# Splitting the adjacency loads of pairs 10 to 17 into per-unit halves, with their own landing semaphores

A Trainium2 kernel in raw Bass, reviewed for correctness before it was run.

## The reference

~~~python
import numpy as np
import jax
import jax.numpy as jnp
def _softmax(x, axis=-1):
    return jax.nn.softmax(x, axis=axis)
def _gelu(x):
    return jax.nn.gelu(x, approximate=True)
def _silu(x):
    return jax.nn.silu(x)
def _sigmoid(x):
    return jax.nn.sigmoid(x)
def _layernorm(x, axis=-1, eps=1e-05):
    m = jnp.mean(x, axis=axis, keepdims=True)
    v = jnp.var(x, axis=axis, keepdims=True)
    return (x - m) / jnp.sqrt(v + eps)
def _scatter_add(tgt, idx, src, axis=0):
    return tgt.at[idx].add(src)
def _segment_sum(src, seg, n):
    return jax.ops.segment_sum(src, seg, n)
kernel_name = 'mk_adj_preln_d1_adj_r2_0b76ef'
def setup_inputs(seed: int=0):
    np.random.seed(seed)
    _w = jnp.asarray
    def _rec_inputs():
        import jax
        import jax.numpy as jnp
        _gk = jax.random.key(seed)
        x = -0.0005207 + 1.001 * jax.random.normal(jax.random.fold_in(_gk, 1), (4096, 128), jnp.float32)
        _w = (1.0 + jnp.arange(4096, dtype=jnp.float32)) ** (-0.5)
        _w = _w / _w.mean()
        _pij = jnp.clip(0.00195312 * _w[:, None] * _w[None, :], 0.0, 1.0)
        _a = jax.random.uniform(jax.random.fold_in(_gk, 2), (4096, 4096)) < _pij
        adj = _a.astype(jnp.int32)
        return (x, adj)
    x, adj = _rec_inputs()
    def _L0_gnn_setup():
        import jax, jax.numpy as jnp
        import numpy as np
        N, IN_DIM, OUT_DIM = (4096, 128, 128)
        NEG_INF = -1000000000.0
        key = jax.random.key(seed)
        k1, k2, k3, k4 = jax.random.split(key, 4)
        X = jax.random.normal(k1, (N, IN_DIM), dtype=jnp.float32)
        A = jax.random.randint(k2, (N, N), 0, 2).astype(jnp.int32)
        W_fc = jax.random.normal(k3, (IN_DIM, OUT_DIM), dtype=jnp.float32) * (1.0 / np.sqrt(IN_DIM))
        b_fc = jnp.zeros((OUT_DIM,), dtype=jnp.float32)
        w_att = jax.random.normal(k4, (2 * OUT_DIM,), dtype=jnp.float32) * (1.0 / np.sqrt(2 * OUT_DIM))
        b_att = jnp.zeros((), dtype=jnp.float32)
        return {'X': X, 'A': A, 'W_fc': W_fc, 'b_fc': b_fc, 'w_att': w_att, 'b_att': b_att}
    _L0_gnn_all = _L0_gnn_setup()
    _L0_gnn_in = {k: v for k, v in _L0_gnn_all.items() if k in ('W_fc', 'b_fc', 'w_att', 'b_att')}
    del _L0_gnn_all
    return {'x': x, 'adj': adj, 'L0_gnn_W_fc': _L0_gnn_in['W_fc'], 'L0_gnn_b_fc': _L0_gnn_in['b_fc'], 'L0_gnn_w_att': _L0_gnn_in['w_att'], 'L0_gnn_b_att': _L0_gnn_in['b_att']}
def reference(x, adj, L0_gnn_W_fc, L0_gnn_b_fc, L0_gnn_w_att, L0_gnn_b_att):
    import jax
    import jax.numpy as jnp
    def _L0_gnn_ref(X, A, W_fc, b_fc, w_att, b_att):
        import jax, jax.numpy as jnp
        import numpy as np
        N, IN_DIM, OUT_DIM = (4096, 128, 128)
        NEG_INF = -1000000000.0
        H = X @ W_fc + b_fc
        d = H.shape[1]
        s_src = H @ w_att[:d]
        s_dst = H @ w_att[d:]
        scores = s_src[:, None] + s_dst[None, :] + b_att
        scores = jnp.where(A > 0, scores, jnp.float32(NEG_INF))
        alpha = jax.nn.softmax(scores, axis=1)
        return alpha @ H
    h = jnp.maximum(_layernorm(x, axis=-1), 0.0)
    x = x + _L0_gnn_ref(h, adj, L0_gnn_W_fc, L0_gnn_b_fc, L0_gnn_w_att, L0_gnn_b_att)
    return x
_drawn_inputs = setup_inputs
def setup_inputs(seed=0):
    import zlib
    import numpy as np
    out = dict(_drawn_inputs(seed))
    spreads = {'L0_gnn_b_fc': (0.0, 0.1)}
    factors = {}
    for name, (base, spread) in spreads.items():
        noise = np.random.default_rng([zlib.crc32(name.encode()), seed]).standard_normal(out[name].shape)
        drawn = base * np.exp(spread * noise) if base else spread * noise
        out[name] = jnp.asarray(drawn.astype(out[name].dtype))
    for name, factor in factors.items():
        out[name] = (out[name] * factor).astype(out[name].dtype)
    return out
~~~

## The kernel before

This version passed the check below.

Parts that the change does not touch are left out, as marked.

~~~python
from contextlib import ExitStack
import concourse.bass as bass
from concourse import mybir
P = 128
BLOCK = 512
ALU = mybir.AluOpType
ACT = mybir.ActivationFunctionType
BF16 = mybir.dt.bfloat16
F32 = mybir.dt.float32
F32R = mybir.dt.float32r
I32 = mybir.dt.int32
AX_X = mybir.AxisListType.X
RMAX = bass.bass_isa.ReduceOp.max
NEG_INF = -1.0e9
EPS = 1.0e-5
TINY = 1.0e-30
MAX_SPREAD = 60.0
LOWEST_SCORE = -9.0e8
HALF_NORM = 5.7
HIGH_BITS = -4096
STEEP = 1000.0
GROUPS = [(0, 4), (4, 3), (7, 1)]
RING = 4
MASKS = 6
STAGES = [(0, 4), (4, 8), (8, 16), (16, 32)]
SPANS = [(0, 8), (8, 16), (16, 32)]
def units_of(tiles):
    out = []
    for g, (_, width) in enumerate(GROUPS):
        step = 4 if width == 1 else 1
        out += [(g, t, step) for t in range(0, tiles, step)]
    return out
def gnn_kernel(nc, x, adj_0, adj_1, adj_2, adj, w_fc, w_fc_t_and_a, b_a_b_att, out):
    N, D = x.shape
    T = N // P
    BLOCKS = N // BLOCK
    PER = BLOCK // P
    CHUNKS = T // PER
    STAGE_OF = [next(k for k, (t0, t1) in enumerate(STAGES) if t0 <= t < t1) for t in range(T)]
    adj_g = [adj_0, adj_1, adj_2]
    UNITS = units_of(T)
    FIRST = [min(n for n, u in enumerate(UNITS) if u[0] == g) for g in range(len(GROUPS))]
    COUNT = [sum(u[0] == g for u in UNITS) for g in range(len(GROUPS))]
    LAST = len(UNITS) - 1
    LAST_PAIR = LAST // 2
    LAST_GROUP = len(GROUPS) - 1
    SPLITS = [(0, 1), (1, 2), (2, 4)] + [(t, t + PER) for t in range(PER, T, PER)]
    assert D == P and all(c % 4 == 0 for c in COUNT)
    def split_of(t):
        return next(i for i, (t0, t1) in enumerate(SPLITS) if t0 <= t < t1)
    SHARED = [n for n, u in enumerate(UNITS) if 20 <= n < LAST and n - FIRST[u[0]] >= 4]
    def shared_before(n):
        return sum(m < n for m in SHARED)
    def banks_before(g):
        return sum(w for _, w in GROUPS[:g])
    def fours_before(g):
        return FIRST[g] // 4
    with ExitStack() as ctx:
        def sb(name, shape, dt):
            return ctx.enter_context(nc.sbuf_tensor(name, shape, dt))
        def sem(name):
            return ctx.enter_context(nc.semaphore(name))
        ring = sb("ring", [P, RING, 8 * BLOCK], I32)
        mask = sb("mask", [P, MASKS, 4 * BLOCK], F32R)
        mask_16 = mask[:].rearrange("p m n -> p (m n)").bitcast(BF16).rearrange("p (m n two) -> p m n two", m=MASKS, two=2)
        x_sb = sb("x_sb", [P, T, D], F32)
        relu = sb("relu", [P, T, D], F32)
        high = sb("high", [P, T, D], F32R)
        low = sb("low", [P, T, D], F32R)
        weighted = sb("weighted", [P, 2, PER * D], F32)
        high_bits = sb("high_bits", [P, 2, PER * D], I32)
        row_sum = weighted[:, 0, :].rearrange("p (t d) -> p t d", t=PER)
        ones_over_n = weighted[:, 1, 0:P]
        sums_T = sb("sums_T", [P, 4, BLOCK], F32)
        den_rows = sb("den_rows", [P, BLOCK], F32)
        w_cols = sb("w_cols", [P, T, 32], BF16)
        pick = sb("pick", [P, 4], F32)
        half_steep = sb("half_steep", [P, 1], F32)
        ones_col = sb("ones_col", [P, 1], F32)
        w_sb = sb("w_sb", [P, D], F32)
        w_T_and_a = sb("w_T_and_a", [P, D + 2], F32)
        w_T = w_T_and_a[:, 0:D]
        a_cols = w_T_and_a[:, D:D + 2]
        a_wide = sb("a_wide", [P, 2, P], F32)
        v_rows = sb("v_rows", [P, 2, D], F32)
        product = sb("product", [P, D], F32)
        line = sb("line", [1, 3 * D + 1], F32)
        lines = sb("lines", [P, 3 * D + 1], F32)
        b_row = lines[:, 0:D]
        a_row = lines[:, D:3 * D].rearrange("p (c d) -> p c d", c=2)
        b_att_col = lines[:, 3 * D:3 * D + 1]
        ident = sb("ident", [P, P], F32)
        ones_row = sb("ones_row", [1, P], F32)
        mean_wide = sb("mean_wide", [P, P], F32)
        mean_H = sb("mean_H", [P, D], F32)
        stats = sb("stats", [P, T, 6], F32)
        neg_mean = sb("neg_mean", [P, T], F32)
        mean_diff = sb("mean_diff", [P, T], F32)
        var = sb("var", [P, T], F32)
        rstd = sb("rstd", [P, T], F32)
        minus_half_var = sb("minus_half_var", [P, T], F32)
        newton = sb("newton", [P, T], F32)
        seed = sb("seed", [P, T], I32)
        d_dot = sb("d_dot", [P, T], F32)
        d_raw = sb("d_raw", [P, T], F32)
        w_j = sb("w_j", [P, T], F32)
        w_rest = sb("w_rest", [P, T], F32)
        w_over_std = sb("w_over_std", [P, T], F32)
        dst_square = sb("dst_square", [P, 1], F32)
        minus_bound = sb("minus_bound", [P, 1], F32)
        den = sb("den", [P, 16], F32)
        is_empty = sb("is_empty", [P, len(GROUPS), 16], F32)
        inv_den = sb("inv_den", [P, 16], F32)
        neg_min = sb("neg_min", [P, 1], F32)
        neg_min_all = sb("neg_min_all", [P, 1], F32)
        ab_prod = a_wide[:]
        b_logits = sb("b_logits", [P, 2], F32)
        v_square = sb("v_square", [P, 1], F32)
        fits = sb("fits", [P, 2], F32)
        flag = sb("flag", [P, 1], I32)
        wide = ring[:].rearrange("p r n -> p (r n)")[:, 0:4 * N].rearrange("p (b j) -> p b j", j=N)
        gen_adj = wide[:, 0, :]
        gen_d = wide[:, 1, :].bitcast(F32)
        gen_score = wide[:, 2, :].bitcast(F32)
        gen_prob = wide[:, 3, :].bitcast(F32)
        d_logit = sb("d_logit", [P, T], F32)
        s_logit = sb("s_logit", [P, T], F32)
        gen_x = mean_wide
        gen_sums_T = sums_T[:, 0, 0:P]
        gen_neg_max = sb("gen_neg_max", [P, 1], F32)
        gen_sum = sb("gen_sum", [P, 1], F32)
        gen_inv_sum = sb("gen_inv_sum", [P, 1], F32)
        d_scratch = nc.dram_tensor("d_scratch", [P, T], F32)
        bank = ctx.enter_context(nc.psum_tensor("bank", [P, 8, BLOCK], F32))
        DEN_BANK, OUT_BANK, SMALL_BANK = 4, 5, 7
        ps_v = bank[:, 5, 0:2 * D]
        ps_lines = bank[:, 6, 0:3 * D + 1]
        ps_mean = bank[:, 7, P:2 * P]
        ps_mean_H = bank[:, 7, 2 * P:3 * P]
        ps_transposed = [bank[:, i, :] for i in range(2)]
        ps_gen_sums = bank[:, 2, 0:P]
        ps_gen = bank[:, 3, 0:D]
        w_T_and_a_landed = sem("w_T_and_a_landed")
        w_landed = sem("w_landed")
        line_landed = sem("line_landed")
        x_landed = [sem(f"x_landed{k}") for k in range(len(STAGES))]
        first_landed = [sem(f"first_landed{i}") for i in range(2)]
        pair_landed = [sem(f"pair_landed{c}") for c in range(RING)]
        next_to_last_landed = sem("next_to_last_landed")
        last_landed = [sem(f"last_landed{i}") for i in range(4)]
        cleared = sem("cleared")
        half_steep_ready = sem("half_steep_ready")
        ones_ready = sem("ones_ready")
        pick_set = sem("pick_set")
        constants_ready = sem("constants_ready")
        a_wide_ready = sem("a_wide_ready")
        v_in_psum = sem("v_in_psum")
        vector_chain = sem("vector_chain")
        pool_chain = sem("pool_chain")
        means_ready = sem("means_ready")
        late_means_ready = sem("late_means_ready")
        squares_ready = sem("squares_ready")
        relu_ready = sem("relu_ready")
        v_rows_ready = sem("v_rows_ready")
        lines_in_psum = sem("lines_in_psum")
        lines_ready = sem("lines_ready")
        d_ready = sem("d_ready")
        w_ready = sem("w_ready")
        w_over_std_ready = sem("w_over_std_ready")
        w_cols_ready = sem("w_cols_ready")
        weighted_ready = sem("weighted_ready")
        high_bits_ready = sem("high_bits_ready")
        high_ready = sem("high_ready")
        low_ready = sem("low_ready")
        masks_ready = sem("masks_ready")
        last_blocks_ready = sem("last_blocks_ready")
        last_masks_ready = sem("last_masks_ready")
        sums_done = sem("sums_done")
        sums_copied = sem("sums_copied")
        fours_done = sem("fours_done")
        den_rows_ready = sem("den_rows_ready")
        den_in_psum = sem("den_in_psum")
        den_read = sem("den_read")
        products_done = sem("products_done")
        results_ready = sem("results_ready")
        last_results_ready = sem("last_results_ready")
        row_sum_ready = sem("row_sum_ready")
        mean_in_psum = sem("mean_in_psum")
        mean_wide_ready = sem("mean_wide_ready")
        mean_H_in_psum = sem("mean_H_in_psum")
        neg_min_ready = sem("neg_min_ready")
        neg_min_all_ready = sem("neg_min_all_ready")
        path_chosen = sem("path_chosen")
        out_stored = sem("out_stored")
        gen_d_ready = sem("gen_d_ready")
        gen_d_stored = sem("gen_d_stored")
        gen_d_landed = sem("gen_d_landed")
        gen_rows_landed = sem("gen_rows_landed")
        gen_tile_free = sem("gen_tile_free")
        gen_setup = sem("gen_setup")
        gen_relu_ready = sem("gen_relu_ready")
        gen_chain = sem("gen_chain")
        gen_scores_ready = sem("gen_scores_ready")
        gen_probs_ready = sem("gen_probs_ready")
        gen_transposed = sem("gen_transposed")
        gen_probs_T_ready = sem("gen_probs_T_ready")
        gen_products = sem("gen_products")
        gen_sums_T_ready = sem("gen_sums_T_ready")
        gen_out_in_psum = sem("gen_out_in_psum")
        gen_result_ready = sem("gen_result_ready")
        gen_out_stored = sem("gen_out_stored")
        x_v = x.rearrange("(p t) d -> p t d", p=P)
        out_v = out.rearrange("(p t) d -> p t d", p=P)
        adj_v = adj.rearrange("(p t) j -> p t j", p=P)
        def unit_landed(engine, n):
            pair = n // 2
            if pair == 0:
                engine.wait_ge(first_landed[n], 16)
            elif n == LAST - 1:
                engine.wait_ge(next_to_last_landed, 16)
            else:
                engine.wait_ge(pair_landed[pair % RING], 16 * (pair // RING + (pair % RING > 0)))
        block = ctx.enter_context(nc.Block())
        @block.sync
        def _(sp):
            def slot_free(pair):
                after = 2 * (pair - RING) + 2
                sp.wait_ge(masks_ready, after)
                if shared_before(after) > 0:
                    sp.wait_ge(last_blocks_ready, shared_before(after))
            def load_x(k):
                tiles = slice(*STAGES[k])
                sp.dma_start(x_sb[:, tiles, :], x_v[:, tiles, :]).then_inc(x_landed[k], 16)
            load_x(0)
            load_x(1)
            for i in range(2):
                half = slice(i * 4 * BLOCK, (i + 1) * 4 * BLOCK)
                sp.dma_start(ring[:, 0, half], adj_g[0][0][:, half]).then_inc(first_landed[i], 16)
            load_x(2)
            for pair in range(1, LAST_PAIR):
                g, t0, step = UNITS[2 * pair]
                cols = 2 * step * GROUPS[g][1] * BLOCK
                if pair >= RING:
                    slot_free(pair)
                sp.dma_start(ring[:, pair % RING, 0:cols], adj_g[g][t0 // (2 * step)]).then_inc(pair_landed[pair % RING], 16)
                if pair == 2:
                    load_x(3)
            slot_free(LAST_PAIR)
            sp.dma_start(ring[:, LAST_PAIR % RING, 0:4 * BLOCK], adj_g[2][3][:, 0:4 * BLOCK]).then_inc(next_to_last_landed, 16)
            for i in range(PER):
                cols = slice((PER + i) * BLOCK, (PER + i + 1) * BLOCK)
                sp.dma_start(ring[:, LAST_PAIR % RING, cols], adj_g[2][3][:, cols]).then_inc(last_landed[i], 16)
            for k in range(BLOCKS - 1):
                sp.wait_ge(results_ready, k + 1)
                rows = slice(k * PER, (k + 1) * PER)
                sp.dma_start(out_v[:, rows, :], x_sb[:, rows, :]).then_inc(out_stored, 16)
            for m in range(1, PER, 2):
                row = (BLOCKS - 1) * PER + m
                sp.wait_ge(last_results_ready, m + 1)
                sp.dma_start(out_v[:, row, :], x_sb[:, row, :]).then_inc(out_stored, 16)
            sp.wait_ge(path_chosen, 1)
            general = sp.value_load(flag[0:1, 0:1], min_val=0, max_val=1)
            with sp.If(general != 0):
                sp.wait_ge(gen_d_ready, 1)
                sp.dma_start(d_scratch.ap(), d_logit[:]).then_inc(gen_d_stored, 16)
                sp.wait_ge(gen_d_stored, 16)
                sp.dma_start(gen_d, d_scratch.ap().rearrange("p t -> (p t)").partition_broadcast(P)).then_inc(gen_d_landed, 16)
                sp.wait_ge(out_stored, 16 * (BLOCKS - 1 + PER))
                with sp.Fori(0, T) as s:
                    sp.wait_ge(gen_tile_free, s + 1)
                    sp.dma_start(gen_adj, adj_v[:, bass.ds(s, 1), :].rearrange("p o j -> p (o j)")).then_inc(gen_rows_landed, 16)
                    sp.dma_start(gen_x[:], x_v[:, bass.ds(s, 1), :].rearrange("p o d -> p (o d)")).then_inc(gen_rows_landed, 16)
                    sp.wait_ge(gen_result_ready, s + 1)
                    sp.dma_start(out_v[:, bass.ds(s, 1), :].rearrange("p o d -> p (o d)"), gen_x[:]).then_inc(gen_out_stored, 16)
                    sp.wait_ge(gen_out_stored, s * 16 + 16)
                    sp.sem_inc(gen_tile_free, 1)
            sp.end_ifs()
        @block.gpsimd
        def _(pool):
            nc.gpsimd.memset(ones_row[:], 1.0).then_inc(ones_ready, 1)
            nc.gpsimd.memset(half_steep[:], -0.5 * STEEP).then_inc(half_steep_ready, 1)
            nc.gpsimd.memset(ident[:], 0.0).then_inc(cleared, 1)
            nc.gpsimd.memset(pick[:], 0.0).then_inc(cleared, 1)
            nc.gpsimd.memset(ones_col[:], 1.0).then_inc(cleared, 1)
            nc.gpsimd.memset(w_cols[:].rearrange("p t c -> p (t c)").bitcast(F32), 0.0).then_inc(cleared, 1)
            pool.wait_ge(w_T_and_a_landed, 16)
            nc.gpsimd.tensor_copy(a_wide[:], a_cols.unsqueeze(2).to_broadcast([P, 2, P])).then_inc(a_wide_ready, 1)
            pool.wait_ge(a_wide_ready, 1)
            pool.wait_ge(cleared, 4)
            for q in range(4):
                nc.gpsimd.memset(pick[32 * q:32 * q + 32, q:q + 1], 1.0).then_inc(pick_set, 1)
            pool.wait_ge(pick_set, 4)
            nc.gpsimd.affine_select(out=ident[:], in_=ident[:], compare_op=ALU.not_equal, fill=1.0, base=0,
                                    pattern=[[-1, P]], channel_multiplier=1).then_inc(constants_ready, 1)
            for k, (t0, t1) in enumerate(STAGES):
                tiles = slice(t0, t1)
                pool.wait_ge(w_ready, k + 1)
                nc.gpsimd.tensor_copy(w_cols[:, tiles, 0], w_j[:, tiles]).then_inc(pool_chain, 1)
                pool.wait_ge(pool_chain, 3 * k + 1)
                nc.gpsimd.tensor_tensor(w_rest[:, tiles], w_j[:, tiles], w_cols[:, tiles, 0], ALU.subtract).then_inc(pool_chain, 1)
                pool.wait_ge(pool_chain, 3 * k + 2)
                nc.gpsimd.tensor_copy(w_cols[:, tiles, 1], w_rest[:, tiles]).then_inc(pool_chain, 1)
                pool.wait_ge(pool_chain, 3 * k + 3)
                nc.gpsimd.tensor_tensor(w_cols[:, tiles, 2], w_rest[:, tiles], w_cols[:, tiles, 1], ALU.subtract).then_inc(w_cols_ready, 1)
            pool.wait_ge(neg_min_ready, 1)
            nc.gpsimd.partition_all_reduce(neg_min_all[:], neg_min[:], P, RMAX).then_inc(neg_min_all_ready, 1)
        @block.scalar
        def _(act):
            act.dma_start(w_T_and_a[:], w_fc_t_and_a).then_inc(w_T_and_a_landed, 16)
            act.dma_start(line[:], b_a_b_att.unsqueeze(0)).then_inc(line_landed, 16)
            act.dma_start(w_sb[:], w_fc).then_inc(w_landed, 16)
            def weigh(u):
                t0, t1 = SPLITS[u]
                if u >= 2:
                    act.wait_ge(low_ready, u - 1)
                for t in range(t0, t1):
                    at = slice((t - t0) * D, (t - t0 + 1) * D)
                    last = nc.scalar.activation(weighted[:, u % 2, at], relu[:, t, :], ACT.Copy, scale=w_over_std[:, t:t + 1])
                last.then_inc(weighted_ready, 1)
            def take_high(u):
                t0, t1 = SPLITS[u]
                act.wait_ge(high_bits_ready, u + 1)
                nc.scalar.copy(high[:, t0:t1, :].rearrange("p t d -> p (t d)"),
                               high_bits[:, u % 2, 0:(t1 - t0) * D].bitcast(F32)).then_inc(high_ready, 1)
            def relu_tiles(t0, t1):
                for t in range(t0, t1):
                    nc.scalar.activation(relu[:, t, :], x_sb[:, t, :], ACT.Relu, bias=neg_mean[:, t:t + 1]).then_inc(relu_ready, 1)
            LATE = SPANS[1][0]
            def late_means(t0, t1):
                if t0 in (SPANS[1][0], SPANS[2][0]):
                    act.wait_ge(x_landed[STAGE_OF[t0]], 16)
                for t in range(t0, t1):
                    nc.scalar.activation(low[:, t, :], x_sb[:, t, :], ACT.Copy, scale=-1.0 / D,
                                         accum_out=neg_mean[:, t:t + 1]).then_inc(late_means_ready, 1)
            def late_squares(t0, t1):
                for t in range(t0, t1):
                    act.wait_ge(late_means_ready, t - LATE + 1)
                    nc.scalar.activation(high[:, t, :], x_sb[:, t, :], ACT.Square, bias=neg_mean[:, t:t + 1],
                                         accum_out=var[:, t:t + 1]).then_inc(squares_ready, 1)
            def row_weights_of(k):
                tiles = slice(*STAGES[k])
                act.wait_ge(d_ready, k + 1)
                nc.scalar.activation(w_j[:, tiles], d_raw[:, tiles], ACT.Exp, bias=minus_bound[:]).then_inc(w_ready, 1)
            act.wait_ge(means_ready, 1)
            relu_tiles(0, 4)
            act.wait_ge(v_in_psum, 1)
            nc.scalar.copy(v_rows[:].rearrange("p c d -> p (c d)"), ps_v).then_inc(v_rows_ready, 1)
            relu_tiles(4, 8)
            row_weights_of(0)
            act.wait_ge(w_over_std_ready, 1)
            weigh(0)
            weigh(1)
            take_high(0)
            weigh(2)
            take_high(1)
            late_means(8, 12)
            take_high(2)
            late_means(12, 16)
            row_weights_of(1)
            late_squares(8, 12)
            act.wait_ge(w_over_std_ready, 2)
            weigh(3)
            late_squares(12, 16)
            take_high(3)
            relu_tiles(8, 16)
            act.wait_ge(lines_in_psum, 1)
            nc.scalar.copy(lines[:], ps_lines).then_inc(lines_ready, 1)
            late_means(16, 24)
            row_weights_of(2)
            late_means(24, 27)
            act.wait_ge(w_over_std_ready, 3)
            weigh(4)
            weigh(5)
            take_high(4)
            take_high(5)
            late_means(27, 32)
            late_squares(16, 32)
            relu_tiles(16, 32)
            row_weights_of(3)
            act.wait_ge(w_over_std_ready, 4)
            for u in range(6, 10):
                weigh(u)
                if u > 6:
                    take_high(u - 1)
            take_high(9)
            def copy_den(g):
                act.wait_ge(fours_done, (FIRST[g] + COUNT[g]) // 4)
                if g > 0:
                    act.wait_ge(den_in_psum, g)
                nc.scalar.copy(den_rows[:], bank[:, DEN_BANK, :]).then_inc(den_rows_ready, 1)
            def last_block(n):
                g, _, step = UNITS[n]
                cols = step * GROUPS[g][1] * BLOCK
                end = (n % 2 + 1) * cols
                unit_landed(act, n)
                act.wait_ge(fours_done, (n - MASKS) // 4 + 1)
                nc.scalar.activation(mask[:, n % MASKS, cols - BLOCK:cols], ring[:, n // 2 % RING, end - BLOCK:end], ACT.Sigmoid,
                                     bias=half_steep[:], scale=STEEP).then_inc(last_blocks_ready, 1)
            act.wait_ge(half_steep_ready, 1)
# ... lines 400 to 433 left out
        def _(dve):
# ... lines 435 to 439 left out
            def mask_unit(n):
                g, _, step = UNITS[n]
                cols = step * GROUPS[g][1] * BLOCK
                begin = n % 2 * cols
                if n in SHARED:
                    cols -= BLOCK
                unit_landed(dve, n)
                if n >= MASKS:
                    dve.wait_ge(fours_done, (n - MASKS) // 4 + 1)
                nc.vector.tensor_scalar(mask[:, n % MASKS, 0:cols], ring[:, n // 2 % RING, begin:begin + cols], 0.0, None,
                                        ALU.is_gt).then_inc(masks_ready, 1)
            def mask_quarter(n, i):
                if i == 0:
                    unit_landed(dve, n)
                    if n >= MASKS:
                        dve.wait_ge(fours_done, (n - MASKS) // 4 + 1)
                cols = slice(i * BLOCK, (i + 1) * BLOCK)
                last = nc.vector.tensor_scalar(mask[:, n % MASKS, cols], ring[:, n // 2 % RING, (n % 2 * 4 + i) * BLOCK:(n % 2 * 4 + i + 1) * BLOCK],
                                               0.0, None, ALU.is_gt)
                if i == 3:
# ... lines 460 to 470 left out
            def sum_of_halves():
                tiles = slice(*SPANS[0])
                return nc.vector.tensor_tensor(neg_mean[:, tiles], stats[:, tiles, 4], stats[:, tiles, 1], ALU.add)
            def negative_mean():
                tiles = slice(*SPANS[0])
                return nc.vector.tensor_scalar(neg_mean[:, tiles], neg_mean[:, tiles], -0.5, None, ALU.mult)
            def deviations(k, between):
                tiles = slice(*SPANS[k])
                def step(ins, i):
                    chain[0] += 1
                    ins.then_inc(vector_chain, 1)
                    between(i)
                    dve.wait_ge(vector_chain, chain[0])
                if k == 0:
# ... lines 485 to 488 left out
                    link(nc.vector.tensor_scalar(var[:, tiles], var[:, tiles], 1.0 / D, EPS, ALU.mult, ALU.add))
                    step(nc.vector.tensor_tensor(var[:, tiles], var[:, tiles], mean_diff[:, tiles], ALU.add), 0)
                else:
                    dve.wait_ge(squares_ready, tiles.stop - SPANS[1][0])
                    step(nc.vector.tensor_scalar(var[:, tiles], var[:, tiles], 1.0 / D, EPS, ALU.mult, ALU.add), 0)
                nc.vector.tensor_scalar(minus_half_var[:, tiles], var[:, tiles], -0.5, None, ALU.mult)
                step(nc.vector.tensor_scalar(seed[:, tiles], var[:, tiles].bitcast(I32), 1, None, ALU.logical_shift_right), 1)
                step(nc.vector.tensor_scalar(rstd[:, tiles].bitcast(I32), seed[:, tiles], -1.0, float(0x5F3759DF), ALU.mult, ALU.add), 2)
                for i in range(3, 12, 3):
                    step(nc.vector.tensor_tensor(newton[:, tiles], rstd[:, tiles], rstd[:, tiles], ALU.mult), i)
                    step(nc.vector.tensor_tensor(newton[:, tiles], newton[:, tiles], minus_half_var[:, tiles], ALU.mult), i + 1)
                    step(nc.vector.scalar_tensor_tensor(out=rstd[:, tiles], in0=newton[:, tiles], scalar=1.5, in1=rstd[:, tiles],
                                                        op0=ALU.add, op1=ALU.mult), i + 2)
            def between_0(i):
                if i == 5:
                    dve.wait_ge(v_rows_ready, 1)
                    nc.vector.scalar_tensor_tensor(out=product[:], in0=v_rows[:, 1, :], scalar=0.0, in1=v_rows[:, 1, :],
                                                   op0=ALU.max, op1=ALU.mult, accum_out=dst_square[:])
                elif 6 <= i < 10:
                    dot_of(i - 6)
                elif i == 10:
                    mask_quarter(0, 0)
            def between_1(i):
                if i < 8:
                    dot_of(8 + i)
            def between_2(i):
                if i < 4:
                    dot_of(16 + i)
                elif i < 8:
                    mask_quarter(12, i - 4)
                else:
                    dot_of(12 + i)
            def scores(k, last_dot=None):
                tiles = slice(*STAGES[k])
                if last_dot is not None:
                    link(last_dot)
                nc.vector.tensor_tensor(d_raw[:, tiles], d_dot[:, tiles], rstd[:, tiles], ALU.mult).then_inc(d_ready, 1)
            def row_weights(k):
                tiles = slice(*STAGES[k])
                dve.wait_ge(w_ready, k + 1)
                nc.vector.tensor_tensor(w_over_std[:, tiles], w_j[:, tiles], rstd[:, tiles], ALU.mult).then_inc(w_over_std_ready, 1)
            def split(u):
                t0, t1 = SPLITS[u]
                cols = (t1 - t0) * D
                dve.wait_ge(weighted_ready, u + 1)
                if u >= 2:
                    dve.wait_ge(high_ready, u - 1)
                nc.vector.tensor_scalar(high_bits[:, u % 2, 0:cols], weighted[:, u % 2, 0:cols].bitcast(I32), HIGH_BITS, None,
                                        ALU.bitwise_and).then_inc(high_bits_ready, 1)
                dve.wait_ge(high_bits_ready, u + 1)
                nc.vector.tensor_tensor(low[:, t0:t1, :].rearrange("p t d -> p (t d)"), weighted[:, u % 2, 0:cols],
                                        high_bits[:, u % 2, 0:cols].bitcast(F32), ALU.subtract).then_inc(low_ready, 1)
            def inverse_of(g):
                count = GROUPS[g][1] * PER
# ... lines 543 to 550 left out
            def result_of(g, b, done):
# ... lines 552 to 560 left out
                for m in range(PER):
                    row = x_sb[:, k * PER + m, :]
                    col = slice(m * width + b, m * width + b + 1)
                    last = nc.vector.scalar_tensor_tensor(out=row, in0=bank[:, OUT_BANK + k % 2, m * D:(m + 1) * D],
                                                          scalar=inv_den[:, col], in1=row, op0=ALU.mult, op1=ALU.add)
# ... lines 566 to 620 left out
            for n in range(20, LAST):
# ... lines 622 to 638 left out
                if n in range(23, 23 + CHUNKS):
                    for i in range(PER):
                        t = (n - 23) * PER + i
                        if n == 23:
                            last = nc.vector.tensor_scalar(row_sum[:, i, :], relu[:, t, :], rstd[:, t:t + 1], None, ALU.mult)
                        else:
                            last = nc.vector.scalar_tensor_tensor(out=row_sum[:, i, :], in0=relu[:, t, :], scalar=rstd[:, t:t + 1],
                                                                  in1=row_sum[:, i, :], op0=ALU.mult, op1=ALU.add)
# ... lines 647 to 679 left out
            for i in range(PER):
                cols = slice(i * BLOCK, (i + 1) * BLOCK)
                dve.wait_ge(last_landed[i], 16)
                far = slice((PER + i) * BLOCK, (PER + i + 1) * BLOCK)
                nc.vector.tensor_scalar(mask[:, LAST % MASKS, cols], ring[:, LAST_PAIR % RING, far], 0.0, None,
                                        ALU.is_gt).then_inc(last_masks_ready, 1)
            result_of(1, 2, results_ready)
# ... lines 687 to 729 left out
        def _(pe):
# ... lines 731 to 737 left out
            def sums(n, tiles=None):
                g, t0, step = UNITS[n]
                width = GROUPS[g][1]
                if n < LAST:
                    pe.wait_ge(masks_ready, n + 1)
                if n in SHARED:
                    pe.wait_ge(last_blocks_ready, shared_before(n + 1))
                for i in tiles or range(step):
                    t = t0 + i
                    if n == LAST:
                        pe.wait_ge(last_masks_ready, i + 1)
                    if g == 0 and t in [s[0] for s in SPLITS]:
                        pe.wait_ge(high_ready, split_of(t) + 1)
                    for b in range(width):
                        if g > 0 and t == 0:
                            pe.wait_ge(sums_copied, banks_before(g - 1) + b + 1)
                        cols = slice((i * width + b) * BLOCK, (i * width + b + 1) * BLOCK)
                        nc.tensor.matmul(bank[:, b, :], high[:, t, :], mask[:, n % MASKS, cols],
                                         start=(t == 0), stop=False)
                    if g == 0 and t in [s[0] for s in SPLITS]:
                        pe.wait_ge(low_ready, split_of(t) + 1)
                    for b in range(width):
                        cols = slice((i * width + b) * BLOCK, (i * width + b + 1) * BLOCK)
                        last = nc.tensor.matmul(bank[:, b, :], low[:, t, :], mask[:, n % MASKS, cols],
                                                start=False, stop=(t == T - 1))
                        if t == T - 1:
                            last.then_inc(sums_done, 1)
            def denominators(first):
                g = UNITS[first][0]
                width = GROUPS[g][1]
                if first == FIRST[g] and g > 0:
                    pe.wait_ge(den_rows_ready, g)
                if g == 0:
# ... lines 771 to 773 left out
                for n in range(first, first + 4):
                    _, t0, step = UNITS[n]
                    for q in range(width * step):
                        t = t0 + q // width
                        last = nc.tensor.matmul(bank[32 * q:32 * q + 32, DEN_BANK, :], w_cols[:, t, :],
                                                mask_16[:, n % MASKS, q * BLOCK:(q + 1) * BLOCK, 1],
# ... lines 780 to 782 left out
            def den_columns(g):
                width = GROUPS[g][1]
                rows = 32 * width if width > 1 else P
                of = pick[0:rows, 0:width] if width > 1 else ones_col[:]
                pe.wait_ge(den_rows_ready, g + 1)
                if g > 0:
# ... lines 789 to 802 left out
            for n in range(0, LAST, 2):
                g = UNITS[n][0]
                sums(n)
                if n + 1 < LAST:
                    sums(n + 1)
                else:
                    sums(LAST, range(PER - 1))
                    pe.wait_ge(last_masks_ready, PER)
# ... lines 811 to 838 left out
            with pe.If(general != 0):
                with pe.Fori(0, T) as s:
# ... lines 841 to 843 left out
                    for k in range(CHUNKS + 1):
# ... lines 845 to 851 left out
                        if k >= 1:
                            j = k - 1
                            pe.wait_ge(gen_probs_T_ready, s * CHUNKS + j + 1)
                            for q in range(PER):
                                last = nc.tensor.matmul(ps_gen_sums, relu[:, j * PER + q, :], weighted[:, j % 2, q * P:(q + 1) * P],
                                                        start=(j == 0 and q == 0), stop=(j == CHUNKS - 1 and q == PER - 1))
                            last.then_inc(gen_products, 1)
                    pe.wait_ge(gen_sums_T_ready, s + 1)
                    nc.tensor.matmul(ps_gen, gen_sums_T, w_sb[:], start=True, stop=True).then_inc(gen_out_in_psum, 1)
            pe.end_ifs()
def kernel(x, adj, L0_gnn_W_fc, L0_gnn_b_fc, L0_gnn_w_att, L0_gnn_b_att):
# ... lines 863 to 872 left out
    for g, (b0, width) in enumerate(GROUPS):
        step = 4 if width == 1 else 1
        step *= 2
        part = adj_t[:, :, b0 * BLOCK:(b0 + width) * BLOCK].reshape(tiles // step, step, P, width * BLOCK)
        parts[f"adj_{g}"] = np.ascontiguousarray(part.transpose(0, 2, 1, 3)).reshape(tiles // step, P, step * width * BLOCK)
    arrays = {
        "x": x, **parts, "adj": adj, "w_fc": w,
# ... lines 880 to 883 left out
    ins = [nc.dram_tensor(k, v.shape, mybir.dt.from_np(v.dtype), kind="ExternalInput").ap() for k, v in arrays.items()]
    out = nc.dram_tensor("out", x.shape, mybir.dt.from_np(x.dtype), kind="ExternalOutput").ap()
# ... lines 886 to 888 left out
~~~

## The change

The adjacency matrix streams through a four-slot ring in pairs of units, and except in the first and the last pair a unit could not be masked until its whole pair had arrived. For pairs 10 to 17 the load is now issued as two DMAs, one per unit. The first unit of a pair can therefore start as soon as its own half is in SBUF. `half_landed[0]` and `half_landed[1]` count the first and second halves, and the `pair_landed` counts for later pairs skip the halved ones.

~~~diff
--- before.py
+++ after.py
@@ -21,8 +21,9 @@
 STEEP = 1000.0
 GROUPS = [(0, 4), (4, 3), (7, 1)]
 RING = 4
 MASKS = 6
+HALVED = range(10, 18)
 STAGES = [(0, 4), (4, 8), (8, 16), (16, 32)]
 SPANS = [(0, 8), (8, 16), (16, 32)]
 def units_of(tiles):
     out = []
@@ -145,8 +146,9 @@
         line_landed = sem("line_landed")
         x_landed = [sem(f"x_landed{k}") for k in range(len(STAGES))]
         first_landed = [sem(f"first_landed{i}") for i in range(2)]
         pair_landed = [sem(f"pair_landed{c}") for c in range(RING)]
+        half_landed = [sem(f"half_landed{i}") for i in range(2)]
         next_to_last_landed = sem("next_to_last_landed")
         last_landed = [sem(f"last_landed{i}") for i in range(4)]
         cleared = sem("cleared")
         half_steep_ready = sem("half_steep_ready")
@@ -215,12 +217,15 @@
         def unit_landed(engine, n):
             pair = n // 2
             if pair == 0:
                 engine.wait_ge(first_landed[n], 16)
+            elif pair in HALVED:
+                engine.wait_ge(half_landed[n % 2], 16 * (pair - HALVED.start + 1))
             elif n == LAST - 1:
                 engine.wait_ge(next_to_last_landed, 16)
             else:
-                engine.wait_ge(pair_landed[pair % RING], 16 * (pair // RING + (pair % RING > 0)))
+                whole = [p for p in range(1, pair + 1) if p % RING == pair % RING and p not in HALVED]
+                engine.wait_ge(pair_landed[pair % RING], 16 * len(whole))
         block = ctx.enter_context(nc.Block())
         @block.sync
         def _(sp):
             def slot_free(pair):
@@ -241,9 +246,14 @@
                 g, t0, step = UNITS[2 * pair]
                 cols = 2 * step * GROUPS[g][1] * BLOCK
                 if pair >= RING:
                     slot_free(pair)
-                sp.dma_start(ring[:, pair % RING, 0:cols], adj_g[g][t0 // (2 * step)]).then_inc(pair_landed[pair % RING], 16)
+                if pair in HALVED:
+                    for i in range(2):
+                        half = slice(i * cols // 2, (i + 1) * cols // 2)
+                        sp.dma_start(ring[:, pair % RING, half], adj_g[g][t0 // (2 * step)][:, half]).then_inc(half_landed[i], 16)
+                else:
+                    sp.dma_start(ring[:, pair % RING, 0:cols], adj_g[g][t0 // (2 * step)]).then_inc(pair_landed[pair % RING], 16)
                 if pair == 2:
                     load_x(3)
             slot_free(LAST_PAIR)
             sp.dma_start(ring[:, LAST_PAIR % RING, 0:4 * BLOCK], adj_g[2][3][:, 0:4 * BLOCK]).then_inc(next_to_last_landed, 16)
~~~

## The check

The check is the build for the chip, then a run in the instruction-level simulator with its race detector on. The run must end, and the outputs must be finite and agree with the reference within bounds. The ways it can end:

A. it passes
B. a data race: two accesses to the same memory (SBUF, PSUM or DRAM) that nothing orders, a PSUM bank conflict among them
C. a semaphore race: a wait that different increments can meet, or an increment or clear that is not ordered with a wait and can change what the wait sees
D. deadlock or hang: instructions wait on each other for ever, whether the build finds the cycle, the simulator stops, or the run times out
E. NaN or inf turns up in an output or on the way
F. wrong values: finite, but they differ from the reference by more than the check allows
G. a read of memory that was never written or still holds another tile's data, or an access out of bounds
H. the build refuses the kernel: no space, an operand or instruction that the hardware rules do not allow, or a check of the builder such as low-precision accumulation
I. the chip stops the program with an error

## The review, before the run

**Shapes and slices.** Group 0 has 32 units, group 1 has 32 and group 2 has 8, so `LAST` = 71 and `LAST_PAIR` = 35. Pairs 10–15 are in group 0 with `cols` = 4096, so the halves are 0:2048 and 2048:4096. Pairs 16 and 17 are in group 1 with `cols` = 3072, so the halves are 1536 wide. `mask_unit` reads from `begin = n % 2 * cols` with per-unit `cols` of 2048 or 1536. Each half is exactly one unit. Safe.

**Counts on `pair_landed`.** For pair 18, `whole` is [2, 6, 18], giving 48, and slot 2 has received three whole loads. For pair 20 it is [4, 8, 20], also 48. Pairs below 10 get the old values. Pair 35 still uses its own semaphores. The totals match, so there is no hang.

**Counts on `half_landed`.** Pair p waits for 16·(p − 9), and eight DMAs reach 128 on each semaphore. The totals match.

**Ring reuse (WAR).** `slot_free` is unchanged and covers both halves. It waits on `masks_ready`, and on `last_blocks_ready` for the block that ScalarE masks. Safe provided the landing waits mean what they claim.

**Earliest special units.** Unit 12, masked in quarters, belongs to pair 6 and is not halved. Units 0 and 1 keep `first_landed`. Safe.

**What a wait on `half_landed` proves.** This is the place that deserves the least trust. The old scheme had one semaphore per ring slot. Pair p + 4 is issued only after pair p was waited for and masked, so at most one DMA per semaphore was in flight. The x stages, `first_landed` and `last_landed` also have one semaphore per transfer. The new semaphores are indexed only by half, and all eight pairs share them.

SP issues pair 10 after `masks_ready` ≥ 14, pair 11 after 16, pair 12 after 18 and pair 13 after 20. Those thresholds cover units 0–19 only, and `shared_before` is 0 for all four. None of them depends on unit 20 having been waited for. The first `slot_free` that does is pair 14's, at `masks_ready` ≥ 22.

When VectorE or ScalarE executes `engine.wait_ge(half_landed[n % 2], 16 * (pair - HALVED.start + 1))` for unit 20, up to four first-half DMAs (pairs 10–13) may be in flight. All of them increment `half_landed[0]`. The wait asks for 16, and up to 64 may be arriving.

The Trainium skill's page "DMA: Bandwidth & Descriptors" says a transfer's sixteen increments come from independent engines, and that DMAs issued by one engine do not complete in FIFO order. Fifteen increments from pair 10 and one from pair 11 meet the wait while eight partitions of pair 10's half are still missing. That page names this sharing as a hazard and asks for one semaphore per in-flight slot.

Issuing everything from SP does not order the completions. No other wait in `unit_landed` closes the gap, because a halved pair takes only this branch. Unit 21 has the same problem on `half_landed[1]`, as do the later halved pairs.

In a timed run the transfers may well land in order and the numbers come out right. The race detector, however, should see that different unordered increments can meet the wait. The same weakness could be reported as a ring read unordered with its DMA write, but the ambiguous wait comes first. Eight semaphores indexed by slot and half, counted per slot, would restore the old guarantee.

**Other `out_stored`-style sharing.** That semaphore is also incremented by many DMAs, but the visible wait is for the full total, which is unambiguous. It is no precedent for waiting at intermediate values.

**Numerics, PSUM and build.** Arithmetic, banks and dtypes are untouched. Two more semaphores fit. The half slices are plain column ranges over 128 partitions.

Chances: A 10%, B 6%, C 79%, D 2%, E 0.5%, F 1%, G 0.5%, H 0.5%, I 0.5%.

Forecast: C

## The result

The version failed with a semaphore race.

~~~text
SemaphoreRace: Activation (I-468) waits for semaphore $113 half_landed0 >= 16, which can be met by SP (I-74) (incremented it to 16) and also by SP (I-83) (incremented it to 64): on hardware the wait may pass after either.
~~~

## The repair

A later version passed the same check. Against the failing version:

~~~diff
--- before.py
+++ after.py
@@ -141,19 +141,19 @@
         ps_transposed = [bank[:, i, :] for i in range(2)]
         ps_gen_sums = bank[:, 2, 0:P]
         ps_gen = bank[:, 3, 0:D]
         w_T_and_a_landed = sem("w_T_and_a_landed")
         w_landed = sem("w_landed")
         line_landed = sem("line_landed")
         x_landed = [sem(f"x_landed{k}") for k in range(len(STAGES))]
         first_landed = [sem(f"first_landed{i}") for i in range(2)]
         pair_landed = [sem(f"pair_landed{c}") for c in range(RING)]
-        half_landed = [sem(f"half_landed{i}") for i in range(2)]
+        half_landed = [[sem(f"half_landed{c}_{i}") for i in range(2)] for c in range(RING)]
         next_to_last_landed = sem("next_to_last_landed")
         last_landed = [sem(f"last_landed{i}") for i in range(4)]
         cleared = sem("cleared")
         half_steep_ready = sem("half_steep_ready")
         ones_ready = sem("ones_ready")
         pick_set = sem("pick_set")
         constants_ready = sem("constants_ready")
         a_wide_ready = sem("a_wide_ready")
         v_in_psum = sem("v_in_psum")
@@ -213,19 +213,19 @@
         gen_out_stored = sem("gen_out_stored")
         x_v = x.rearrange("(p t) d -> p t d", p=P)
         out_v = out.rearrange("(p t) d -> p t d", p=P)
         adj_v = adj.rearrange("(p t) j -> p t j", p=P)
         def unit_landed(engine, n):
             pair = n // 2
             if pair == 0:
                 engine.wait_ge(first_landed[n], 16)
             elif pair in HALVED:
-                engine.wait_ge(half_landed[n % 2], 16 * (pair - HALVED.start + 1))
+                engine.wait_ge(half_landed[pair % RING][n % 2], 16 * ((pair - HALVED.start) // RING + 1))
             elif n == LAST - 1:
                 engine.wait_ge(next_to_last_landed, 16)
             else:
                 whole = [p for p in range(1, pair + 1) if p % RING == pair % RING and p not in HALVED]
                 engine.wait_ge(pair_landed[pair % RING], 16 * len(whole))
         block = ctx.enter_context(nc.Block())
         @block.sync
         def _(sp):
             def slot_free(pair):
@@ -244,19 +244,19 @@
             load_x(2)
             for pair in range(1, LAST_PAIR):
                 g, t0, step = UNITS[2 * pair]
                 cols = 2 * step * GROUPS[g][1] * BLOCK
                 if pair >= RING:
                     slot_free(pair)
                 if pair in HALVED:
                     for i in range(2):
                         half = slice(i * cols // 2, (i + 1) * cols // 2)
-                        sp.dma_start(ring[:, pair % RING, half], adj_g[g][t0 // (2 * step)][:, half]).then_inc(half_landed[i], 16)
+                        sp.dma_start(ring[:, pair % RING, half], adj_g[g][t0 // (2 * step)][:, half]).then_inc(half_landed[pair % RING][i], 16)
                 else:
                     sp.dma_start(ring[:, pair % RING, 0:cols], adj_g[g][t0 // (2 * step)]).then_inc(pair_landed[pair % RING], 16)
                 if pair == 2:
                     load_x(3)
             slot_free(LAST_PAIR)
             sp.dma_start(ring[:, LAST_PAIR % RING, 0:4 * BLOCK], adj_g[2][3][:, 0:4 * BLOCK]).then_inc(next_to_last_landed, 16)
             for i in range(PER):
                 cols = slice((PER + i) * BLOCK, (PER + i + 1) * BLOCK)
                 sp.dma_start(ring[:, LAST_PAIR % RING, cols], adj_g[2][3][:, cols]).then_inc(last_landed[i], 16)
~~~

## Which parts matter

Each of these was run through the same check:

- only the part of the repair at lines 222 to 222 (from `engine.wait_ge(half_landed[n % 2], 16 * (pair - HALVED.start + 1))`) of the failing version: was refused by the build ("IndexError: list index out of range /   line 317, in gnn_kernel: @block.scalar /   line 413, in _: last_block(n)")
- only the part of the repair at lines 253 to 253 (from `sp.dma_start(ring[:, pair % RING, half], adj_g[g][t0 // (2 * step)][:,`) of the failing version: was refused by the build ("IndexError: list index out of range /   line 896, in kernel: gnn_kernel(nc, *ins, out) /   line 229, in gnn_kernel: @block.sync")
- the repair without its part at lines 150 to 150 (from `half_landed = [sem(f"half_landed{i}") for i in range(2)]`) of the failing version: was refused by the build ("IndexError: list index out of range /   line 896, in kernel: gnn_kernel(nc, *ins, out) /   line 229, in gnn_kernel: @block.sync")

## Why

**The lines.** The change gives all eight halved pairs two semaphores in total, one per half: `half_landed = [sem(f"half_landed{i}") for i in range(2)]`. SP posts each half with `.then_inc(half_landed[i], 16)`. The consumer waits with `engine.wait_ge(half_landed[n % 2], 16 * (pair - HALVED.start + 1))`. Such a wait identifies a transfer only if no later transfer on the same semaphore, issued without waiting for the earlier one to land, can be in flight when it is evaluated. The four-slot ring allows later ones.

**The waiter.** A threshold of 16 gives `pair` = 10, and `half_landed0` means an even unit, so the wait is for unit 20. Unit 20 is in `SHARED` (20 − 0 ≥ 4). ScalarE therefore waits for it in `last_block`, through `unit_landed(act, n)`, and that is the Activation wait in the message.

**The two increments.** Each first half adds 16, in the order pair 10, 11, 12, 13. The increment to 16 is pair 10's first half and the increment to 64 is pair 13's.

Before issuing pair p, `slot_free` waits for `masks_ready` ≥ 2(p − 4) + 2 and, if any shared units lie below that number, for `last_blocks_ready`. For pairs 10 to 13 the thresholds are 14, 16, 18 and 20. `shared_before(20)` is 0, so none of these four issues depends on ScalarE having passed its wait for unit 20.

Pair 14 is the first that does depend on it. Its threshold is 22 and `shared_before(22)` is 2, so it waits for units 20 and 21 on both engines. Pair 13's increment to 64 is thus the last one that can come before the wait, and 64 is the value the tool prints.

**What goes wrong.** The wait asks for 16 while up to 64 may be arriving. It can be met partly by increments of transfers other than the one whose data is about to be read. The baseline did not have this: `pair_landed` had one semaphore per slot, and pair p + 4 is issued only after pair p has been waited for and masked.

**The repair.** The semaphores become `half_landed[pair % RING][n % 2]`, eight in all, and the count becomes `16 * ((pair - HALVED.start) // RING + 1)`. Pairs 10 to 13 use slots 2, 3, 0, 1 and wait for 16. Pairs 14 to 17 reuse those slots and wait for 32. The second transfer on a semaphore is pair p + 4, whose `slot_free` requires both units of pair p to be masked, ScalarE's shared blocks included. Both engines have therefore passed the wait for 16 before the count can move beyond 16. This is a real ordering, not a silenced check.

**Which parts matter.** The repair has three parts: the allocation, the wait and the increment. The runs of parts ended in `IndexError: list index out of range`: pair 10 indexes slot 2 of a two-element list. They show that the new wait and the new increment need the new allocation in order to build. They do not test any part's effect on the race. Line 150 alone was not run.

The slices, the `slot_free` code and the `whole` count for `pair_landed` are unchanged by the repair and are not where the fault lies.

**Not settled.** The tool stopped at one wait. By the same arithmetic the waits of pairs 11 to 16, and the second-half semaphore, are exposed too, but no run reports them. No run shows whether the simulated data would have been wrong.

## On a chip

It could do harm: the Trainium skill's page "DMA: Bandwidth & Descriptors" says that when two DMAs in flight share a semaphore, the later one's early engine completions can fill the count, and it reports partitions read stale on trn2. Here a mask could be computed from the adjacency block the slot held before, which would give finite wrong values. This rests on that page and the code; the version was not run on a chip.

## The review in hindsight

The deciding step was to compute the `slot_free` thresholds of pairs 10 to 13 and see that they "cover units 0–19 only", so that four first halves may be in flight when unit 20 waits for 16. That gave the range 16 to 64, and the tool printed exactly those two values. Comparing with the baseline's one semaphore per ring slot showed which guarantee had been dropped, and the proposed eight semaphores are what the repair uses.

One statement is too broad: "as do the later halved pairs". Pair 17 waits for 16·8 = 128, which is the full total of its semaphore, so only all eight transfers together can meet it. Pairs 14 to 16 are exposed, with thresholds 80, 96 and 112 while pair 17 may already be issued (its `slot_free` needs `masks_ready` ≥ 28 and `last_blocks_ready` ≥ 8, which cover units up to 27 only). The review itself made the distinction between intermediate and full totals for `out_stored`, but did not apply it here.

## What to carry to other kernels

When a load is split or its semaphores are regrouped, count for each wait how many transfers on that semaphore can already be issued, using the slot-free thresholds as numbers. If more than one can be in flight, a wait for a total that leaves one of them out does not identify the transfer, even when one engine issues them all in order and the totals match. One way out is to index the semaphore by the ring slot as well as by the piece; then check that the reuse wait of the slot comes after the landing wait of every engine that waits on that semaphore.
